# A change to a kernel

A Trainium2 kernel in raw Bass. Each change is traced through the code before it is run; then its result is given, and at the end why.

## The inputs

From the reference program:

~~~python
kernel_name = 'mk_flamingo_gated_d2_seqx_r4_f86d08'
~~~

The reference program's inputs, by name, type and shape:

~~~text
x: float32 [16, 100, 256]
ctx_768: float32 [16, 361, 192]
g_xattn: float32 [2]
g_ffn: float32 [2]
L0_xattn_Wq: float32 [256, 256]
L0_xattn_bq: float32 [256]
L0_xattn_Wk: float32 [192, 256]
L0_xattn_bk: float32 [256]
L0_xattn_Wv: float32 [192, 256]
L0_xattn_bv: float32 [256]
L0_xattn_W1: float32 [256, 512]
L0_xattn_b1: float32 [512]
L0_xattn_W2: float32 [512, 256]
L0_xattn_b2: float32 [256]
L0_ffn_Wq: float32 [256, 512]
L0_ffn_bq: float32 [512]
L0_ffn_bn_gamma: float32 [64]
L0_ffn_bn_beta: float32 [64]
L0_ffn_sub_key0: float32 [32, 32]
L0_ffn_sub_key1: float32 [32, 32]
L0_ffn_expert_down: float32 [256, 256]
L0_ffn_expert_up: float32 [256, 256]
L1_xattn_Wq: float32 [256, 512]
L1_xattn_Wk: float32 [192, 512]
L1_xattn_Wv: float32 [192, 512]
L1_xattn_Wo: float32 [512, 256]
L1_xattn_bo: float32 [256]
L1_ffn_w1: float32 [8, 256, 1024]
L1_ffn_w2: float32 [8, 1024, 256]
~~~

## The kernel

This version passes the check below. Parts that the changes do not touch are left out, as marked.

~~~python
from contextlib import ExitStack
import concourse.bass as bass
from concourse import mybir
F32 = mybir.dt.float32
BF16 = mybir.dt.bfloat16
F32R = mybir.dt.float32r
ALU = mybir.AluOpType
ACT = mybir.ActivationFunctionType
AX = mybir.AxisListType
B, S, D = 16, 100, 256
M, DC = 361, 192
DT = DC - 128
# ... lines 13 to 19 left out
TOP, NKEY, NEXP = 4, 32, 256
WK = B * 4
EPS = 1e-5
TINY = 1e-24
def program(nc, x, ctxT, g_xattn, g_ffn, Wq0, bq0, Wk0, bk0, Wv0, bv0, W1, b1, W2, b2, Wqf, bqf, gamma, beta,
            key0, key1, downT, up, Wq1, Wk1, Wv1, Wo1, bo1, w1T, w2, out):
    with ExitStack() as stack:
# ... lines 27 to 31 left out
        def bank(n, *dims, parts=128, dt=F32):
            size = 1
            for d in dims:
                size *= d
            ap = psum[0:parts, n, 0:size] if dt == F32 else psum[0:parts, n, :].bitcast(dt)[:, 0:size]
            if len(dims) == 1:
                return ap
            names = " ".join("abc"[:len(dims)])
            return ap.rearrange(f"p ({names}) -> p {names}", **{n: d for n, d in zip("abc", dims)})
# ... lines 41 to 59 left out
        xs = sb("xs", [S, B, D])
        hidden = sb("hidden", [S, B, NEXP])
        qall = sb("qall", [128, 4, B * S])
        qstat = sb("qstat", [128, 4, B, 6])
        prod = sb("prod", [128, 2, D])
# ... lines 65 to 67 left out
        xl = sb("xl", [S, 2, D]); xT = sb("xT", [128, 2, S]); xT2 = sb("xT2", [128, 2, S])
        mx = sb("mx", [S, H0]); parts = sb("parts", [S, 2, 96], BF16); mxb = sb("mxb", [96, 2, 8, S], BF16)
        oTp = sb("oTp", [128, 4, S]); rden = sb("rden", [S, H0]); o = sb("o", [S, HID]); oT = sb("oT", [128, 4, S])
# ... lines 71 to 75 left out
        downs = sb1("downs", [128, 2, NEXP])
        e1 = sb1("e1", [128, 4, D]); e2 = sb1("e2", [128, 4, D])
        qT = sb1("qT", [128, 2, S]); qm = sb1("qm", [128, 2, 2, S])
        qhi = sb1("qhi", [128, 2, 2, S], F32R); qlo = sb1("qlo", [128, 2, 2, S], F32R)
        khi = sb1("khi", [128, 2, MP], F32R); klo = sb1("klo", [128, 2, MP], F32R)
        qstack = sb1("qstack", [96, 2, 2, 4, 2, S], F32R); kstack = sb1("kstack", [96, 2, 2, 4, MP], F32R)
        v0 = sb1("v0", [128, 3, H0, 32])
        prob = sb1("prob", [128, 2, 3, 4, S])
        h = sb1("h", [S, HID]); hT = sb1("hT", [128, 4, S])
        loaded = sem("loaded"); x_loaded = sem("x_loaded"); ctx_loaded = sem("ctx_loaded"); e_loaded = sem("e_loaded")
        late_loaded = sem("late_loaded")
        zeroed = sem("zeroed"); selected = sem("selected"); gates_ready = sem("gates_ready"); consts_ready = sem("consts_ready")
        ring_full = [sem(f"ring_full{i}") for i in range(4)]
        ring_free = [sem(f"ring_free{i}") for i in range(4)]
        st_full = [sem(f"st_full{i}") for i in range(2)]
        st_free = [sem(f"st_free{i}") for i in range(2)]
        o_full = sem("o_full"); o_free = sem("o_free")
        tail_full = sem("tail_full"); tail_free = sem("tail_free")
        ln1_stat = sem("ln1_stat"); ln1_var = sem("ln1_var"); ln1_eps = sem("ln1_eps"); ln1_rstd = sem("ln1_rstd"); xl1_ready = sem("xl1_ready")
        ln2_stat = sem("ln2_stat"); ln2_var = sem("ln2_var"); ln2_eps = sem("ln2_eps"); ln2_rstd = sem("ln2_rstd"); xl2_ready = sem("xl2_ready")
        q_masked = sem("q_masked"); q_hi = sem("q_hi"); q_lo = sem("q_lo"); k_hi = sem("k_hi")
        qstack_loaded = sem("qstack_loaded"); kstack_loaded = sem("kstack_loaded"); padded = sem("padded")
        wparts_ready = sem("wparts_ready"); wstage_loaded = sem("wstage_loaded"); halves = sem("halves")
        ctx_hi = sem("ctx_hi"); ctx_lo = sem("ctx_lo"); ctx_mix = sem("ctx_mix")
        biased = sem("biased"); parts_hi = sem("parts_hi"); parts_ready = sem("parts_ready")
        rden_ready = sem("rden_ready"); qstat_done = sem("qstat_done"); mul_done = sem("mul_done")
        def need(eng, s, value):
# ... lines 103 to 112 stand in the diff
            order = RING if not isinstance(b, int) or b < B - 1 else [n for n in RING if n not in NEXT]
            i = order.index(name)
            return i % 4, b * (len(RING) // 4) + i // 4 + 1
        def stb(name, b):
# ... lines 117 to 123 stand in the diff
                step(i * 2 + 1, 1, True, True, True)
                step(i * 2 + 2, 0, True, True, True)
            step(B - 1, 1, True, True, False)
            step(B, 0, False, True, False)
        chunk = [slice(m, m + 128) for m in MSTART]
        PASSES = [(0, 0), (0, 1), (1, 0), (2, 2), (3, 3)]
        def split_hi(act, n, loaded_sem, hi):
            act.wait_ge(loaded_sem, 48 * n + 48)
            nc.scalar.activation(cparts[:, 0, :], ctx[:, 0, :], ACT.Identity).then_inc(hi, 1)
            nc.scalar.activation(cparts[:, 3, :], ctx[:, 1, :], ACT.Identity).then_inc(hi, 1)
        def split_lo(pool, n, hi, lo):
            pool.wait_ge(hi, 2 * n + 2)
            nc.gpsimd.tensor_tensor(cparts[:, 1, :], ctx[:, 0, :], cparts[:, 0, :].bitcast(F32), ALU.subtract).then_inc(lo, 1)
        def split_mix(dve, n, hi, mix):
            dve.wait_ge(hi, 2 * n + 2)
            nc.vector.scalar_tensor_tensor(cparts[:, 2, :], cparts[:, 3, :].bitcast(F32), negupper[:], ctx[:, 1, :], ALU.mult,
                                           ALU.add).then_inc(mix, 1)
        def load_context(eng, b, done):
            eng.dma_start(ctx[:, 0, 0:M], ctxT[b, 0:128, :]).then_inc(done, 16)
            for i in range(2):
                eng.dma_start(ctx[64 * i:64 * i + 64, 1, 0:M], ctxT[b, 128:DC, :]).then_inc(done, 16)
        wstage = qall[:].rearrange("p c n -> p (c n)")[:, 0:2 * 1536].rearrange("p (k n) -> p k n", k=2)
        with nc.Block() as block:
            @block.sync
            def _(sp):
# ... lines 149 to 170 left out
                sp.dma_start(downs[:], downT.rearrange("(k p) n -> p k n", p=128)).then_inc(loaded, 16)
# ... lines 172 to 177 left out
                def load_stacks(b, p):
                    bk, n = ring("k1", b - 1)
                    sp.wait_ge(ring_free[bk], n + 1)
# ... lines 181 to 193 left out
                def step(b, p, two_more):
                    bk, n = ring("prod", b)
# ... lines 196 to 202 left out
                with sp.Fori(0, (B - 2) // 2) as i:
                    step(i * 2, 0, True)
                    step(i * 2 + 1, 1, True)
                step(B - 2, 0, False)
# ... lines 207 to 209 left out
            def _(pool):
                for t in (ident, identb, samedim, parts, partmask):
                    nc.gpsimd.memset(t[:], 0.0).then_inc(zeroed, 1)
                for t in (quads, ones4, lastmask, v0):
# ... lines 214 to 245 left out
                select(v0[:, 2, :, :].rearrange("p h d -> p (h d)"), [[0, H0 * 32]], -OVERLAP, ALU.is_ge, 0.0)
# ... lines 247 to 260 left out
                def mask_queries(b):
                    bk, n = ring("q", b - 1)
                    pool.wait_ge(ring_free[bk], n + 1)
# ... lines 264 to 268 left out
                def step(b, p, attn, after, more):
                    if more:
                        root1(b + 1)
                        split_lo(pool, b + 1, ctx_hi, ctx_lo)
                    if after:
# ... lines 274 to 278 left out
                    if more:
# ... lines 280 to 287 left out
            def _(act):
# ... lines 289 to 292 left out
                nc.scalar.activation(wctx[:, 2, :], wstage[:, 1, :], ACT.Identity).then_inc(wparts_ready, 1)
                act.wait_ge(padded, 1)
                def drain_tail(name, b, dst, src, func=ACT.Copy):
                    act.wait_ge(tail_full, tail(name, b) + 1)
                    nc.scalar.activation(dst, src, func).then_inc(tail_free, 1)
                def round_keys(b, c):
                    bk, n = ring(f"k{c}", b - 1)
                    act.wait_ge(ring_full[bk], n + 1)
                    nc.scalar.activation(khi[:, c, :], bank(bk, MP), ACT.Identity, bias=bk0s[:, c:c + 1]).then_inc(k_hi, 1)
                def drain_xT(b):
                    bk, n = ring("xT", b - 1)
                    act.wait_ge(ring_full[bk], n + 1)
                    nc.scalar.activation(xT[:], bank(bk, 2, S), ACT.Copy).then_inc(ring_free[bk], 1)
                def round_queries(b):
                    act.wait_ge(q_masked, b + 1)
                    nc.scalar.activation(qhi[:], qm[:], ACT.Identity).then_inc(q_hi, 1)
                def step(b, p, attn, after, more):
                    t = b - 1
                    if after:
                        drain_tail("oT", t, oT[:, 0:2, :], bank(7, 2, S))
                    if more:
                        bk, n = ring("v2", b)
                        act.wait_ge(ring_full[bk], n + 1)
                        split_hi(act, b + 1, ctx_loaded, ctx_hi)
# ... lines 317 to 338 stand in the diff
                for c in range(2):
                    round_keys(0, c)
                drain_xT(0)
                round_queries(0)
                steps(act, step)
            @block.vector
            def _(dve):
                def carry():
                    nc.vector.memset(scratch[:], 0.0)
                dve.wait_ge(x_loaded, 16)
                dve.wait_ge(loaded, NLOADED)
                dve.wait_ge(consts_ready, 6)
                dve.wait_ge(selected, 16)
                dve.wait_ge(wparts_ready, 2)
                nc.vector.tensor_tensor(wctx[:, 1, :], wstage[:, 0, :], wctx[:, 0, :].bitcast(F32), ALU.subtract).then_inc(wparts_ready, 1)
                nc.vector.tensor_tensor(wctx[0:64, 3, :], wstage[0:64, 1, :], wctx[0:64, 2, :].bitcast(F32),
                                        ALU.subtract).then_inc(wparts_ready, 1)
                nc.vector.memset(wctx[64:128, 3, :].bitcast(F32), 0.0).then_inc(wparts_ready, 1)
                def norm(b, k, stat_sem, var_sem, rstd_sem, ready):
                    carry()
                    nc.vector.bn_stats(stat[:, k, :], xs[:, b, :]).then_inc(stat_sem, 1)
                    dve.wait_ge(stat_sem, b + 1)
                    carry()
                    nc.vector.bn_aggr(mv[:, k, :], stat[:, k, :]).then_inc(var_sem, 1)
# ... lines 363 to 366 left out
                def key_remainder(b, c):
                    bk, n = ring(f"k{c}", b - 1)
                    dve.wait_ge(k_hi, 2 * b + c + 1)
                    nc.vector.scalar_tensor_tensor(klo[:, c, :], bank(bk, MP), bk0s[:, c:c + 1], khi[:, c, :].bitcast(F32),
                                                   ALU.add, ALU.subtract).then_inc(ring_free[bk], 1)
                def bias_queries(b):
                    bk, n = ring("q", b - 1)
                    dve.wait_ge(ring_full[bk], n + 1)
                    nc.vector.tensor_tensor(qT[:], bank(bk, 2, S), bq0s[:].unsqueeze(2).broadcast_to([128, 2, S]),
                                            ALU.add).then_inc(ring_free[bk], 1)
                def step(b, p, attn, after, more):
                    t = b - 1
                    def drain_values(mc):
                        bk, n = ring(f"v{mc}", b)
                        dve.wait_ge(ring_full[bk], n + 1)
                        src = bank(bk, H0, D0)
                        if mc < 2:
                            nc.vector.tensor_tensor(v0[:, mc, :, 0:D0], src, bv0b[:].rearrange("p (h d) -> p h d", h=H0),
                                                    ALU.add).then_inc(ring_free[bk], 1)
                        else:
                            nc.vector.scalar_tensor_tensor(v0[:, mc, :, 0:D0], src, lastmask[:],
                                                           bv0m[:].rearrange("p (h d) -> p h d", h=H0), ALU.mult,
                                                           ALU.add).then_inc(ring_free[bk], 1)
                    def maxima(i):
                        bk, n = ring(f"s{i}", b)
# ... lines 392 to 399 stand in the diff
                        nc.vector.tensor_tensor(parts[:, c, 32:40], mx[:, 8 * c:8 * c + 8], parts[:, c, 0:8],
                                                ALU.subtract).then_inc(parts_ready, 1)
                    def spread(c):
                        dve.wait_ge(tail_full, tail(f"m{c}", t) + 1)
                        nc.vector.tensor_tensor(mxb[:, c, :, :],
                                                bank(7, S, parts=96, dt=BF16).unsqueeze(1).broadcast_to([96, 8, S]),
                                                partmask[:].unsqueeze(2).broadcast_to([96, 8, S]), ALU.mult).then_inc(tail_free, 1)
                    if attn:
                        drain_values(0)
                    if after:
                        dve.wait_ge(tail_full, tail("nat", t) + 1)
                        nat = bank(7, H0, 32, parts=S)
                        nc.vector.reciprocal(rden[:], nat[:, :, D0]).then_inc(rden_ready, 1)
                        dve.wait_ge(rden_ready, t + 1)
                        nc.vector.tensor_tensor(o[:, 0:D].rearrange("p (h d) -> p h d", h=H0), nat[:, :, 0:D0],
                                                rden[:].unsqueeze(2).broadcast_to([S, H0, D0]), ALU.mult).then_inc(tail_free, 1)
                    if attn:
                        drain_values(1)
                        drain_values(2)
                    if more:
                        norm(b + 1, 0, ln1_stat, ln1_var, ln1_rstd, xl1_ready)
                    if after:
                        dve.wait_ge(tail_full, tail("h", t) + 1)
                        nc.vector.tensor_tensor(h[:], bank(7, HID, parts=S), b1b[:], ALU.add).then_inc(tail_free, 1)
                    if more:
                        split_mix(dve, b + 1, ctx_hi, ctx_mix)
                        norm_apply(b + 1, 0, ln1_rstd, xl1_ready)
                    if attn:
                        bk, n = ring("prod", b)
                        dve.wait_ge(ring_full[bk], n + 1)
                        if isinstance(b, int) and b == 0:
                            nc.vector.tensor_copy(prod[:], bank(bk, 2, D)).then_inc(ring_free[bk], 1)
                        else:
                            nc.vector.tensor_tensor(prod[:], bank(bk, 2, D), prod[:], ALU.add).then_inc(ring_free[bk], 1)
                    if attn:
                        for i in range(4):
                            maxima(i)
                    if after:
                        dve.wait_ge(tail_full, tail("y", t) + 1)
                        dve.wait_ge(biased, t + 1)
                        nc.vector.scalar_tensor_tensor(xs[:, t, :], bank(7, D, parts=S), tgate[0:S, 0:1], xs[:, t, :],
                                                       ALU.mult, ALU.add).then_inc(tail_free, 1)
                        dve.wait_ge(tail_free, tail("y", t) + 1)
                        norm(t, 1, ln2_stat, ln2_var, ln2_rstd, xl2_ready)
                    if attn:
                        maxima(4)
                        maxima(5)
                    if after:
# ... lines 448 to 458 stand in the diff
                        maxima(8)
                        maxima(9)
                    if after:
                        dve.wait_ge(tail_full, tail("qf", t) + 1)
# ... lines 463 to 474 stand in the diff
                    if after:
                        dve.wait_ge(tail_free, tail("qf", t) + 1)
                        carry()
                        for c in range(4):
                            nc.vector.bn_stats(qstat[:, c, t, :], qall[:, c, bass.ts(t, S)]).then_inc(qstat_done, 1)
                split_mix(dve, 0, ctx_hi, ctx_mix)
                norm(0, 0, ln1_stat, ln1_var, ln1_rstd, xl1_ready)
                norm_apply(0, 0, ln1_rstd, xl1_ready)
                for c in range(2):
                    key_remainder(0, c)
                bias_queries(0)
                steps(dve, step)
            @block.tensor
            def _(pe):
                pe.wait_ge(loaded, NLOADED)
                pe.wait_ge(consts_ready, 6)
                pe.wait_ge(selected, 16)
                pe.wait_ge(wparts_ready, 5)
                def project(name, b, dst, pairs):
                    bk, n = ring(name, b)
                    need(pe, ring_free[bk], n)
                    for j in range(len(pairs)):
                        lhs, rhs = pairs[j]
                        last = nc.tensor.matmul(dst(bk), lhs, rhs, start=j == 0, stop=j == len(pairs) - 1)
# ... lines 499 to 504 left out
                def transpose_x(b):
                    bk, n = ring("xT", b - 1)
                    need(pe, ring_free[bk], n)
                    pe.wait_ge(xl1_ready, b + 1)
                    for k in range(2):
                        last = nc.tensor.transpose(bank(bk, 2, S)[:, k, :], xl[:, 0, 128 * k:128 * k + 128], ident[0:S, 0:S])
                    last.then_inc(ring_full[bk], 1)
                def queries(b):
                    xbk, xn = ring("xT", b - 1)
                    bk, n = ring("q", b - 1)
                    need(pe, ring_free[bk], n)
                    pe.wait_ge(ring_free[xbk], xn + 1)
                    for mo in range(2):
                        for k in range(2):
                            last = nc.tensor.matmul(bank(bk, 2, S)[:, mo, :], wq0[:, k, 128 * mo:128 * mo + 128], xT[:, k, :],
                                                    start=k == 0, stop=k == 1)
                    last.then_inc(ring_full[bk], 1)
                def step(b, p, attn, after, more):
                    t = b - 1
                    def open_tail(name):
                        need(pe, tail_free, tail(name, t))
                    def scores(*heads):
                        for i in heads:
                            bk, n = ring(f"s{i}", b)
                            need(pe, ring_free[bk], n)
                            c, hd = divmod(i, 8)
                            nc.tensor.matmul(bank(bk, MP, parts=S), qstack[:, p, c, hd // 2, hd % 2, :], kstack[:, p, c, hd // 2, :],
                                             start=True, stop=True).then_inc(ring_full[bk], 1)
                    def put_parts(c):
                        open_tail(f"m{c}")
                        pe.wait_ge(parts_ready, 2 * b + c + 1)
                        nc.tensor.transpose(bank(7, S, parts=96, dt=BF16), parts[:, c, :], identb[0:S, 0:S]).then_inc(tail_full, 1)
                    def tscores(i):
                        g, mc = divmod(i, 3)
                        c = g // 2
                        hs = slice(4 * (g % 2), 4 * (g % 2) + 4)
                        if mc == 0 and g % 2 == 0:
                            pe.wait_ge(tail_free, tail(f"m{c}", t) + 1)
                        k, n = stb(f"t{i}", b)
                        need(pe, st_free[k], n)
                        dst = bank(4 + k, 4 * S)
                        nc.tensor.matmul(dst, negones[:], mxb[:, c, hs, :].rearrange("p h s -> p (h s)"), start=True, stop=False)
                        for a in range(2):
                            q = 2 * (g % 2) + a
                            last = nc.tensor.matmul(dst[:, 2 * S * a:2 * S * a + 2 * S], kstack[:, p, c, q, chunk[mc]],
                                                    qstack[:, p, c, q, :, :].rearrange("p a s -> p (a s)"), start=False, stop=a == 1)
                        last.then_inc(st_full[k], 1)
                    def values(i):
                        g, mc = divmod(i, 3)
                        if i == 0:
                            need(pe, o_free, b)
                        k, n = stb(f"t{i}", b)
                        pe.wait_ge(st_free[k], n + 1)
                        for j in range(4):
                            last = nc.tensor.matmul(psum[32 * j:32 * j + 32, 6, g * S:(g + 1) * S], v0[:, mc, 4 * g + j, :],
                                                    prob[:, g % 2, mc, j, :], start=mc == 0, stop=mc == 2)
                        if i == 11:
                            last.then_inc(o_full, 1)
                    def values_of(mc):
                        project(f"v{mc}", b, lambda k: bank(k, D), [(cparts[:, x, chunk[mc]], wctx[:, w, VAL0]) for w, x in PASSES])
                    if attn:
                        values_of(0)
                    if after:
                        pe.wait_ge(o_free, t + 1)
                        open_tail("nat")
                        for g in range(4):
                            last = nc.tensor.transpose(bank(7, 4, 128, parts=S)[:, g, :], oTp[:, g, :], ident[:])
                        last.then_inc(tail_full, 1)
# ... lines 573 to 575 left out
                    if after:
                        open_tail("oT")
                        for k in range(2):
                            last = nc.tensor.transpose(bank(7, 2, S)[:, k, :], o[:, 128 * k:128 * k + 128], ident[0:S, 0:S])
                        last.then_inc(tail_full, 1)
                    def expert_product(mo):
                        bk, n = ring("prod", b)
                        if mo == 0:
                            pe.wait_ge(e_loaded, 32 * b + 32)
                            need(pe, ring_free[bk], n)
                        for k in range(4):
                            last = nc.tensor.matmul(bank(bk, 2, D)[:, mo, :], e1[:, k, 128 * mo:128 * mo + 128], e2[:, k, :],
                                                    start=k == 0, stop=k == 3)
                        if mo == 1:
                            last.then_inc(ring_full[bk], 1)
                    if attn:
                        expert_product(0)
                    if after:
                        open_tail("h")
                        for k in range(2):
                            last = nc.tensor.matmul(bank(7, HID, parts=S), oT[:, k, :], w1s[:, k, :], start=k == 0, stop=k == 1)
                        last.then_inc(tail_full, 1)
                    if attn:
                        expert_product(1)
                    if after:
                        open_tail("hT")
                        for k in range(4):
                            last = nc.tensor.transpose(bank(7, 4, S)[:, k, :], h[:, 128 * k:128 * k + 128], ident[0:S, 0:S])
                        last.then_inc(tail_full, 1)
                    if attn:
                        pe.wait_ge(kstack_loaded, 12 * 16 * (b + 1))
                        pe.wait_ge(qstack_loaded, 12 * 16 * (b + 1))
                        scores(0, 1, 2, 3)
                    if after:
                        open_tail("y")
                        for k in range(4):
# ... lines 612 to 618 stand in the diff
                        pe.wait_ge(xl2_ready, t + 1)
                        open_tail("x2T")
                        for k in range(2):
                            last = nc.tensor.transpose(bank(7, 2, S)[:, k, :], xl[:, 1, 128 * k:128 * k + 128], ident[0:S, 0:S])
                        last.then_inc(tail_full, 1)
# ... lines 624 to 629 stand in the diff
                        for mo in range(4):
                            for k in range(2):
                                last = nc.tensor.matmul(bank(7, 4, S)[:, mo, :], wqf[:, k, 128 * mo:128 * mo + 128], xT2[:, k, :],
# ... lines 633 to 662 stand in the diff
                    keys(0, c)
                transpose_x(0)
                queries(0)
                steps(pe, step)
        early.close()
        agg = sb("agg", [128, 4, 2]); mean = sb("mean", [128, 1]); dev = sb("dev", [128, 4]); spreads = sb("spreads", [128, 4])
        varq = sb("varq", [128, 1]); rstdq = sb("rstdq", [128, 1]); qscale = sb("qscale", [128, 1]); qshift = sb("qshift", [128, 1])
        keysq = sb("keysq", [128, NKEY]); keyn = sb("keyn", [128, 1]); keyr = sb("keyr", [128, 1])
        keyd = sb("keyd", [128, 128]); keyT = sb("keyT", [128, 128])
        ups = sb("ups", [128, 2, D]); wq1 = sb("wq1", [128, 2, HID]); wo1 = sb("wo1", [128, 4, D])
        weights_loaded = sem("weights_loaded"); agg_ready = sem("agg_ready"); mean_summed = sem("mean_summed"); bn_step = sem("bn_step")
        spread_summed = sem("spread_summed"); varq_ready = sem("varq_ready"); rstdq_ready = sem("rstdq_ready")
        rstdq_eps = sem("rstdq_eps"); keyn_ready = sem("keyn_ready"); keyr_ready = sem("keyr_ready"); keyd_ready = sem("keyd_ready")
        keyT_full = sem("keyT_full"); gelu_done = sem("gelu_done")
        with nc.Block() as block:
            @block.sync
            def _(sp):
                for w, src in ((ups, up), (wq1, Wq1), (wo1, Wo1)):
                    sp.dma_start(w[:], src.rearrange("(k p) n -> p k n", p=128)).then_inc(weights_loaded, 16)
                sp.wait_ge(weights_loaded, 3 * 16)
            @block.scalar
            def _(act):
                nc.scalar.activation(hidden[:], hidden[:], ACT.Gelu).then_inc(gelu_done, 1)
                act.wait_ge(gelu_done, 1)
# ... lines 687 to 733 left out
        kT1 = sb("kT1", [128, 4, M]); v1 = sb("v1", [128, 3, H1, D1]); qz1 = sb("qz1", [128, 4, 2, S])
# ... lines 735 to 740 left out
        prb = sb("prb", [S, 8, 2, NKEY]); outer = sb("outer", [S, 8, NEXP]); wt = sb("wt", [S, NEXP]); beyond = sb("beyond", [S, 1])
        gw = sb("gw", [S, NEXP]); gT = sb("gT", [128, 2, S])
# ... lines 743 to 755 left out
        A3 = {n: i for i, n in enumerate(["k0", "k1", "q", "k2", "k3", "v0", "v1", "v2"] + [f"s{i}" for i in range(H1)])}
        R3 = ["oT", "y", "x4T", "out"]
# ... lines 758 to 760 left out
        def f3(name, b):
            if not isinstance(b, int):
                return 7 + 5 * b + F3.index(name)
            uses = [(s, n) for s in range(-2, B) for n in F3 if (s < B - 2 if n in ("n2", "sc") else -1 <= s < B - 1)]
            return uses.index((b, name))
        def r3(name, t):
            return t * len(R3) + R3.index(name)
        def steps(eng, step):
# ... lines 769 to 771 left out
            with eng.Fori(1, B - 2) as b:
                step(b, True, True, True, True)
            step(B - 2, True, True, True, False)
            step(B - 1, True, True, False, False)
            step(B, False, True, False, False)
        with nc.Block() as block:
            @block.sync
            def _(sp):
# ... lines 780 to 788 left out
                with sp.Fori(1, B - 1) as b:
                    next_context(b + 1)
                    store(b - 1)
                store(B - 2)
                store(B - 1)
                sp.wait_ge(stored, 16 * B)
            @block.gpsimd
            def _(pool):
# ... lines 797 to 802 left out
                def step(b, attn, after, mix, choose):
# ... lines 804 to 817 left out
                    if after:
# ... lines 819 to 827 left out
            def _(act):
# ... lines 829 to 832 left out
                def step(b, attn, after, mix, choose):
# ... lines 834 to 840 left out
                    if after:
                        act.wait_ge(r_full, r3("oT", t) + 1)
                        nc.scalar.activation(oT[:], bank(7, 4, S), ACT.Copy).then_inc(r_free, 1)
                    if attn:
                        for c in range(2, 4):
                            drain(f"k{c}", b, kT1[:, c, :], lambda k: bank(k, M))
                        for mc in range(2):
                            drain(f"v{mc}", b, v1[:, mc, :, :], lambda k: bank(k, H1, D1), ACT.Identity)
                        drain("v2", b, v1[:, 2, :, :], lambda k: bank(k, H1, D1), ACT.Identity, scale=lastmask[:])
                    if mix:
                        split_hi(act, b + 1, ctx3_loaded, ctx3_hi)
                    def exponentials(*heads):
                        for h in heads:
                            if attn:
                                k, n = a3(f"s{h}", b)
                                act.wait_ge(negmax_ready, H1 * b + h + 1)
                                nc.scalar.activation(p1[:, h, :], bank(k, M, parts=S), ACT.Exp, bias=negmax[:, h:h + 1],
                                                     accum_out=den1[:, h:h + 1]).then_inc(a_free[k], 1)
# ... lines 859 to 863 left out
                    exponentials(0, 1)
                    if after:
                        act.wait_ge(r_full, r3("x4T", t) + 1)
                        nc.scalar.activation(xT2[:], bank(7, 2, S), ACT.Copy).then_inc(r_free, 1)
# ... lines 868 to 870 left out
                    exponentials(2)
                    for h in range(5):
                        drain_transposed(h)
                        exponentials(h + 3)
                    drain_transposed(5)
                    if mix:
                        act.wait_ge(f_full, f3("x3T", b) + 1)
                        nc.scalar.activation(xT[:], bank(6, 2, S), ACT.Copy).then_inc(f_free, 1)
# ... lines 879 to 884 left out
            def _(dve):
# ... lines 886 to 898 left out
                def step(b, attn, after, mix, choose):
                    t, m, f = b - 1, b + 1, b + 2
                    if after:
# ... lines 902 to 904 left out
                        nc.vector.tensor_tensor(o[:].rearrange("p (h d) -> p h d", h=H1), bank(5, H1, D1, parts=S),
# ... lines 906 to 930 left out
                    if after:
                        dve.wait_ge(r_full, r3("y", t) + 1)
                        dve.wait_ge(biased3, t + 1)
                        nc.vector.scalar_tensor_tensor(xs[:, t, :], bank(7, D, parts=S), tgate[0:S, 1:2], xs[:, t, :], ALU.mult,
# ... lines 935 to 937 left out
                    if choose:
                        dve.wait_ge(f_full, f3("n2", b) + 1)
                        nc.vector.tensor_scalar(n2s[:], bank(6, 16, parts=S), TINY, None, ALU.max).then_inc(f_free, 1)
                    if after:
                        norm_apply(t, 1, ln4_rstd, xl4_ready)
                    if mix:
                        dve.wait_ge(beyond_ready, m + 1)
                        dve.wait_ge(wt_ready, m + 1)
                        nc.vector.tensor_tensor(wt[:, NEXP - 1:NEXP], wt[:, NEXP - 1:NEXP], beyond[:], ALU.add).then_inc(wt_whole, 1)
                        dve.wait_ge(wt_whole, m + 1)
                        nc.vector.tensor_tensor(gw[:], wt[:], hidden[:, m, :], ALU.mult).then_inc(gw_ready, 1)
                    def maxima(*heads):
                        for i in heads:
                            if attn:
                                k, n = a3(f"s{i}", b)
                                dve.wait_ge(a_full[k], n + 1)
                                nc.vector.tensor_reduce(negmax[:, i:i + 1], bank(k, M, parts=S), AX.X, ALU.max,
                                                        negate=True).then_inc(negmax_ready, 1)
                    maxima(0, 1, 2)
                    if after:
                        dve.wait_ge(r_full, r3("out", t) + 1)
                        nc.vector.scalar_tensor_tensor(xs[:, t, :], bank(7, D, parts=S), tgate[0:S, 3:4], xs[:, t, :], ALU.mult,
                                                       ALU.add).then_inc(r_free, 1)
                    maxima(3)
                    if mix:
                        dve.wait_ge(f_full, f3("y2", b) + 1)
                        nc.vector.scalar_tensor_tensor(xs[:, m, :], bank(6, D, parts=S), tgate[0:S, 2:3], xs[:, m, :], ALU.mult,
# ... lines 965 to 967 left out
                    maxima(4)
                    if choose:
                        dve.wait_ge(f_full, f3("sc", b) + 1)
                        dve.wait_ge(rn_ready, f + 1)
                        nc.vector.tensor_tensor(score[:, :, 0:NKEY], bank(6, 16, NKEY, parts=S), rn[:].unsqueeze(2).broadcast_to([S, 16, NKEY]),
                                                ALU.mult).then_inc(f_free, 1)
                    maxima(5)
                    if mix:
                        norm_apply(m, 0, ln3_rstd, xl3_ready)
                    maxima(6)
                    if mix:
                        split_mix(dve, b + 1, ctx3_hi, ctx3_mix)
                    maxima(7)
# ... lines 981 to 993 left out
            def _(pe):
                def step(b, attn, after, mix, choose):
# ... lines 996 to 1004 left out
                    def values_of(mc):
                        project(f"v{mc}", lambda k: bank(k, HID), [(cparts[:, x, chunk[mc]], wctx[:, w, VAL1]) for w, x in PASSES])
                    def transposed(h):
                        if attn:
# ... lines 1009 to 1011 left out
                            for mc in range(3):
                                last = nc.tensor.transpose(bank(4, 3, S)[:, mc, :], p1[:, h, chunk[mc]], ident[0:S, 0:S])
                            last.then_inc(t_full, 1)
                    def attend(h):
                        if attn:
# ... lines 1017 to 1019 left out
                            for mc in range(3):
                                last = nc.tensor.matmul(bank(5, H1, D1, parts=S)[:, h, :], pT1[:, h, mc, :], v1[:, mc, h, :],
                                                        start=mc == 0, stop=mc == 2)
                            if h == H1 - 1:
                                last.then_inc(pv_full, 1)
                    def scores(h):
                        if attn:
                            k, n = a3(f"s{h}", b)
                            need(pe, a_free[k], n)
                            nc.tensor.matmul(bank(k, M, parts=S), qz1[:, h // 2, h % 2, :], kT1[:, h // 2, :], start=True,
                                             stop=True).then_inc(a_full[k], 1)
# ... lines 1031 to 1035 left out
                    if after:
                        need(pe, r_free, r3("oT", t))
# ... lines 1038 to 1041 left out
                    if attn:
# ... lines 1043 to 1045 left out
                        for mo in range(4):
                            for j in range(2):
                                last = nc.tensor.matmul(bank(k, 4, S)[:, mo, :], wq1[:, j, 128 * mo:128 * mo + 128], xT[:, j, :],
# ... lines 1049 to 1052 left out
                    if after:
                        need(pe, r_free, r3("y", t))
                        for k in range(4):
                            last = nc.tensor.matmul(bank(7, D, parts=S), oT[:, k, :], wo1[:, k, :], start=k == 0, stop=k == 3)
                        last.then_inc(r_full, 1)
                    if choose:
                        need(pe, f_free, f3("n2", b))
                        pe.wait_ge(qsq_ready, f + 1)
                        for c in range(4):
                            last = nc.tensor.matmul(bank(6, 4, 4, parts=S)[:, c, :], qsq[:, c, :], ones4[:], start=True, stop=True)
# ... lines 1063 to 1067 left out
                    scores(0)
                    scores(1)
                    if after:
# ... lines 1071 to 1081 left out
                    scores(2)
                    transposed(0)
                    if after:
                        need(pe, r_free, r3("out", t))
                        for k in range(2):
                            last = nc.tensor.matmul(bank(7, D, parts=S), xT2[:, k, :], prod[:, k, :], start=k == 0, stop=k == 1)
                        last.then_inc(r_full, 1)
                    scores(3)
                    transposed(1)
                    attend(0)
                    if mix:
                        need(pe, f_free, f3("y2", b))
                        for k in range(2):
                            last = nc.tensor.matmul(bank(6, D, parts=S), gT[:, k, :], ups[:, k, :], start=k == 0, stop=k == 1)
                        last.then_inc(f_full, 1)
                    scores(4)
                    transposed(2)
                    attend(1)
                    if choose:
                        need(pe, f_free, f3("sc", b))
                        for c in range(4):
                            last = nc.tensor.matmul(bank(6, 4, 128, parts=S)[:, c, :], qn[:, c, :], keyT[:], start=True, stop=True)
                        last.then_inc(f_full, 1)
                    scores(5)
                    transposed(3)
                    attend(2)
                    scores(6)
                    transposed(4)
                    attend(3)
                    scores(7)
# ... lines 1112 to 1129 left out
def kernel(**inputs):
# ... lines 1131 to 1134 left out
    laid = {n: _np.asarray(a) for n, a in inputs.items()}
# ... lines 1136 to 1139 left out
    laid["w1T"] = laid["L1_ffn_w1"].transpose(0, 2, 1).reshape(B, 128, 4, D)
    laid["w2"] = laid["L1_ffn_w2"].reshape(B, 128, 4, D)
# ... lines 1142 to 1147 left out
    args.append(nc.dram_tensor("out_0", (B, S, D), _mybir.dt.float32, kind="ExternalOutput").ap())
# ... lines 1149 to 1151 left out
~~~

## The check

Each version is built for the chip and then run in the instruction-level simulator with its race detector on. The run must end, and the outputs must be finite and agree with the reference within bounds. A version can fail by a data race, a semaphore race, a deadlock, NaN or inf, wrong values, a read of memory that it has not written, or a refusal by the build. The simulator fills memory that was never written with NaN and refuses most reads of bytes that still belong to an earlier tile. The race detector takes semaphore waits and drains, with what follows from them, as order. Queue order serves between TensorE's matmuls and transposes, except in the row-tile case below; on another engine it does not order a compute instruction's write after an earlier compute instruction's read, whatever the distance. It also counts as data races, when nothing orders them, two engines on one PSUM bank and 32-partition quadrant, reads included; two matmuls from different row tiles of one tiling mode into one bank and quadrant; and two Pool instructions in which different Q7 cores both read or both write the same 16 partitions, the cores being counted from each operand's start partition. A wait on an engine's compute instruction covers its earlier compute instructions. Most reads of SBUF or PSUM bytes last written under another tensor's name are refused, padding included.

## Change 1, to the kernel above

~~~diff
--- before.py
+++ after.py
@@ -103,10 +103,10 @@
             if not isinstance(value, int) or value > 0:
                 eng.wait_ge(s, value)
         NEXT = ["k0", "k1", "xT", "q"]
-        RING = ["v0", "v1", "v2", "prod", "s0", "s1", "s2", "s3", "s4", "s5", "s6", "s7", "k0", "k1", "s8", "s9", "s10", "s11",
-                "xT", "s12", "q", "s13", "s14", "s15"]
+        RING = ["v0", "v1", "v2", "prod", "s0", "s1", "s2", "s3", "s4", "s5", "xT", "s6", "q", "s7", "k0", "k1", "s8", "s9", "s10",
+                "s11", "s12", "s13", "s14", "s15"]
         ST = [f"t{i}" for i in range(12)]
-        TAIL = ["nat", "oT", "h", "hT", "y", "x2T", "qf", "down", "m0", "m1"]
+        TAIL = ["nat", "oT", "h", "hT", "y", "x2T", "m0", "qf", "down", "m1"]
         def ring(name, b):
             if isinstance(b, int) and b < 0:
                 return NEXT.index(name), 0
@@ -117,7 +117,10 @@
             i = ST.index(name)
             return i % 2, b * (len(ST) // 2) + i // 2
         def tail(name, t):
-            return t * len(TAIL) + TAIL.index(name) + 2
+            if isinstance(t, int) and t < 0:
+                return ["m0", "m1"].index(name)
+            order = TAIL if not isinstance(t, int) or t < B - 1 else [n for n in TAIL if n not in ("m0", "m1")]
+            return t * len(TAIL) + order.index(name) + 2
         def steps(eng, step):
             step(0, 0, True, False, True)
             with eng.Fori(0, (B - 2) // 2) as i:
@@ -317,22 +320,25 @@
                     if after:
                         drain_tail("hT", t, hT[:], bank(7, 4, S), ACT.Relu)
                     if more:
+                        drain_xT(b + 1)
                         round_keys(b + 1, 0)
                     if after:
                         drain_tail("x2T", t, xT2[:], bank(7, 2, S))
                     if more:
                         round_keys(b + 1, 1)
-                        drain_xT(b + 1)
-                    if after:
-                        drain_tail("down", t, hidden[:, t, :], bank(7, NEXP, parts=S))
-                    if attn:
-                        for i in range(12):
+                        round_queries(b + 1)
+                    def exponentials(*chunks):
+                        for i in chunks:
                             sb_, n = stb(f"t{i}", b)
                             act.wait_ge(st_full[sb_], n + 1)
                             nc.scalar.activation(prob[:, i // 3 % 2, i % 3, :, :], bank(4 + sb_, 4, S), ACT.Exp,
                                                  scale=D0 ** -0.5).then_inc(st_free[sb_], 1)
-                            if more and i == 2:
-                                round_queries(b + 1)
+                    if attn:
+                        exponentials(0, 1)
+                    if after:
+                        drain_tail("down", t, hidden[:, t, :], bank(7, NEXP, parts=S))
+                    if attn:
+                        exponentials(*range(2, 12))
                         act.wait_ge(o_full, b + 1)
                         nc.scalar.activation(oTp[:], bank(6, 4, S), ACT.Copy).then_inc(o_free, 1)
                 split_hi(act, 0, ctx_loaded, ctx_hi)
@@ -392,8 +398,8 @@
                         dve.wait_ge(ring_full[bk], n + 1)
                         nc.vector.reduce_max(mx[:, i:i + 1], bank(bk, M, parts=S), AX.X).then_inc(ring_free[bk], 1)
                     def split(c):
-                        for i in range(4):
-                            bk, n = ring(f"s{8 * c + 4 + i}", b)
+                        last_uses = dict(ring(f"s{8 * c + i}", b) for i in range(4, 8))
+                        for bk, n in last_uses.items():
                             dve.wait_ge(ring_free[bk], n + 1)
                         nc.vector.tensor_copy(parts[:, c, 0:8], mx[:, 8 * c:8 * c + 8]).then_inc(parts_hi, 1)
                         dve.wait_ge(parts_hi, 2 * b + c + 1)
@@ -448,11 +454,15 @@
                         norm_apply(t, 1, ln2_rstd, xl2_ready)
                     if attn:
                         maxima(6)
+                    if more:
+                        bias_queries(b + 1)
+                    if attn:
                         maxima(7)
+                        split(0)
                     if more:
                         key_remainder(b + 1, 0)
                     if attn:
-                        split(0)
+                        spread(0)
                     if more:
                         key_remainder(b + 1, 1)
                     if attn:
@@ -463,12 +473,7 @@
                         nc.vector.tensor_tensor(qall[:, :, bass.ts(t, S)], bank(7, 4, S), bqfs[:].unsqueeze(2).broadcast_to([128, 4, S]),
                                                 ALU.add).then_inc(tail_free, 1)
                     if attn:
-                        for i in range(10, 13):
-                            maxima(i)
-                        if more:
-                            bias_queries(b + 1)
-                        spread(0)
-                        for i in range(13, 16):
+                        for i in range(10, 16):
                             maxima(i)
                         split(1)
                         spread(1)
@@ -612,7 +617,15 @@
                             last = nc.tensor.matmul(bank(7, D, parts=S), hT[:, k, :], w2s[:, k, :], start=k == 0, stop=k == 3)
                         last.then_inc(tail_full, 1)
                     if attn:
-                        scores(4, 5, 6, 7)
+                        scores(4, 5)
+                    if more:
+                        transpose_x(b + 1)
+                    if attn:
+                        scores(6)
+                    if more:
+                        queries(b + 1)
+                    if attn:
+                        scores(7)
                     if more:
                         keys(b + 1, 0)
                     if after:
@@ -624,6 +637,7 @@
                     if more:
                         keys(b + 1, 1)
                     if attn:
+                        put_parts(0)
                         scores(8, 9)
                     if after:
                         open_tail("qf")
@@ -633,30 +647,18 @@
                                                         start=k == 0, stop=k == 1)
                         last.then_inc(tail_full, 1)
                     if attn:
-                        scores(10, 11)
-                    if more:
-                        transpose_x(b + 1)
-                    if after:
-                        open_tail("down")
-                        for k in range(2):
-                            last = nc.tensor.matmul(bank(7, NEXP, parts=S), xT2[:, k, :], downs[:, k, :], start=k == 0, stop=k == 1)
-                        last.then_inc(tail_full, 1)
-                    if attn:
-                        scores(12)
-                    if more:
-                        queries(b + 1)
-                    if attn:
-                        put_parts(0)
-                        scores(13, 14, 15)
+                        scores(10, 11, 12, 13, 14, 15)
                         for mc in range(3):
                             bk, n = ring(f"v{mc}", b)
                             pe.wait_ge(ring_free[bk], n + 1)
-                        for i in range(12):
+                        tscores(0)
+                        tscores(1)
+                    if attn:
+                        for i in range(2, 12):
                             if i == 4:
                                 put_parts(1)
                             tscores(i)
-                            if i >= 2:
-                                values(i - 2)
+                            values(i - 2)
                         values(10)
                         values(11)
                 for c in range(2):
~~~

### Trace

1. Hunks in order.
- RING is reordered: xT, s6, q, s7, k0, k1 now follow s5, which changes ring banks 0-3. TAIL is reordered: m0 goes before qf (bank 7, tail_full/tail_free).
- `tail` gets a case for t < 0 and a shortened order for t = B-1.
- ACT: drain_xT moves before round_keys(b+1, 0), and round_queries moves after round_keys(b+1, 1). Exponentials 0 and 1 come before the "down" drain, 2 to 11 after it.
- DVE split: the waits are collected per bank in a dict.
- DVE: bias_queries sits between maxima(6) and (7), split(0) before key_remainder 0, spread(0) between the remainders. maxima 10 to 15 run in one go.
- PE: scores(4, 5), transpose_x, scores(6), queries, scores(7), then keys 0.
- PE: put_parts(0) goes before scores(8, 9).
- PE: after "qf", the old transpose_x, "down", queries and put_parts blocks are removed. scores 10 to 15, tscores(0), tscores(1) and a loop over 2..11 remain.

2. Does the ring order match PE's fills? The indices give v0 to prod banks 0-3, s0-s3 banks 0-3, s4 0, s5 1, xT 2, s6 3, q 0, s7 1, k0 2, k1 3, s8-s11 0-3, s12-s15 0-3. PE fills s4, s5, xT, s6, q, s7, k0, k1, s8 and so on, in that order. There are still 24 entries, so each bank gets 6 uses per step and `b * (len(RING) // 4)` holds. For b = 15 the order has 20 names and NEXT is not filled. The ring is consistent.

3. Does step 0 (b = 0, t = -1, after False) run through? `tail("m0", -1)` is 0 and `tail("m1", -1)` is 1. PE fills s4 and s5, then xT into bank 2 once s2 is free. ACT reaches drain_xT(1) after its context split, with no tail to drain. PE's queries(1) waits on that drain and fills bank 0 after s4 is free. DVE runs maxima(6), bias_queries(1), maxima(7), split(0). PE's keys 0 needs xT freed in bank 2, and keys 1 needs s6 freed in bank 3. ACT rounds key 0, and DVE takes key_remainder 0. PE's put_parts(0) waits `parts_ready` 1, which split(0) gives. DVE's spread(0) waits tail_full 1, which put_parts(0) gives. scores(8) needs q freed, scores(10) needs k0 freed and scores(11) needs k1 freed; all are behind DVE instructions that can run. No cycle shows there. tail_full ends at 2 and tail_free at 2.

4. Does split still cover all eight maxima? For c = 0 the banks are s4 0, s5 1, s6 3, s7 1. The dict keeps s7's larger n for bank 1. s7's max is the last DVE reduction, and a wait on an engine's compute instruction covers its earlier compute instructions, so s0 to s6 are covered too. For c = 1 all four banks appear. Covered.

5. Does the earlier rounding overwrite qhi while it is still in use? PE's queries(b+1) comes after `pe.wait_ge(qstack_loaded, 12 * 16 * (b + 1))`. The new bias, mask and round all hang on that fill, so the stack DMAs of batch b have landed. The `xT` rewrite by drain_xT waits ring_full from a PE transpose that follows the previous queries. Both are ordered.

6. Does the tail sequence have a producer for each name? Step 1 (b = 1, t = 0) has these fills with required free counts: nat 2, oT 3, h 4, hT 5, y 6, x2T 7, m0 8, qf 9, down 10, m1 11. The PE code issues nat, oT, h, hT, y, x2T, put_parts(0) and qf, so tail_full goes 3, 4, 5, 6, 7, 8, 9, 10. The next lines are `scores(10, 11, 12, 13, 14, 15)`, the three waits on v0 to v2, `tscores(0)`, `tscores(1)`, then `if attn:` and `for i in range(2, 12):`. The block with `open_tail("down")` and the `xT2`-by-`downs` matmuls was deleted, and no added line brings it back. The short left-out stretch in the PE step (573 to 575) stands between the nat and oT tails, before xT2 of this batch exists, and the old down block was not there. The two consecutive `if attn:` blocks have nothing between them.

7. Who waits for it? ACT still executes `drain_tail("down", t, hidden[:, t, :], bank(7, NEXP, parts=S))` after `exponentials(0, 1)`. Its wait is tail_full >= tail("down", 0) + 1 = 8 + 2 + 1 = 11. tail_full stands at 10.

8. Could a later PE fill supply the eleventh increment, so that ACT drains wrong data instead? PE goes on: i = 2 needs exponential 0 done, and it is, then values(0) runs. i = 3 needs exponential 1, also done, then values(1) runs. At i = 4 `put_parts(1)` calls `open_tail("m1")`, which needs tail_free >= 11. tail_free has 2 from step 0, six for nat to x2T, one for m0 by spread(0) and one for qf by DVE: 10. The eleventh would be ACT's "down" drain, which itself waits for tail_full 11. PE's tscores(4) stands behind put_parts(1) in the queue. DVE stops in spread(1) for tail_full 12. So PE waits on ACT and ACT waits on PE for ever.

9. Does any other instruction raise either semaphore? tail_full is raised only by PE's tail fills. tail_free is raised by drain_tail, spread and the DVE tail drains (o, h, xs, qall), each once per name and all counted in step 8. Nothing fills the gap.

10. Remaining place: the t = B-1 order drops m0 and m1, leaving down at index 7; PE would not fill it there either. For t = 15 the indices nat to x2T are unchanged and qf becomes 6, consistent with the waits.

11. Weighing: the ring reorder, the split waits and the earlier query path close by the lines quoted. The missing "down" product is certain on every schedule and is met in step 1, the first trip of the first block's loop. The forecast is a hang, with ACT on tail_full 11 and PE on tail_free 11. No printed line gives an earlier race or bad read.

Verdict before the run: it deadlocks (chance of passing: 2 in 100).

### Result

The version deadlocked.

~~~text
DeadlockException: Deadlock detected!
simulate(): machine quiescent with 9 timeline(s) still parked — deadlock:
  Core 0: PE waits for ACT, ACT waits for PE.
  The program has branches, so an instruction said to be still to come may never run.
  Core 0: PE is stuck at I-1788 (RegisterAlu, just before kernel.py:541): tail_free (Sem124) is 10 and must be >= 11. ACT I-525 (Activation, kernel.py:300) adds 1 on each pass of its loop, and ACT is stuck in that loop at I-4323; 37 more instructions would add to it.
  Core 0: ACT is stuck at I-4323 (FusedRegOps, just before kernel.py:300): tail_full (Sem123) is 10 and must be >= 11. PE I-1600 (Matmult, kernel.py:576) adds 1 on each pass of its loop, and PE is stuck in that loop at I-1788; 33 more instructions would add to it.
  Core 0: PL is stuck at I-417 (TensorTensor, kernel.py:258): ln1_var (Sem126) is 3 and must be >= 4. DVE I-870 (BNStatsAggregate, kernel.py:368) adds 1 on each pass of its loop, and DVE is stuck in that loop at I-990; 1 more instruction would add to it.
  Core 0: DVE is stuck at I-990 (TensorTensor, kernel.py:410): tail_full (Sem123) is 10 and must be >= 12. PE I-1600 (Matmult, kernel.py:576) adds 1 on each pass of its loop, and PE is stuck in that loop at I-1788; 33 more instructions would add to it.
  Core 0: SP is 
~~~

## Trying a fix

Steps 6 to 8 found this fault: PE's tail_free at 10 against 11 and ACT's tail_full at 10 against 11 are the missing "down" fill. The repair must issue it after qf and before m1; after `tscores(1)` matches ACT's `exponentials(0, 1)`. No other tail lacks its fill.

~~~diff
--- before.py
+++ after.py
@@ -654,4 +654,9 @@
                         tscores(0)
                         tscores(1)
+                    if after:
+                        open_tail("down")
+                        for k in range(2):
+                            last = nc.tensor.matmul(bank(7, NEXP, parts=S), xT2[:, k, :], downs[:, k, :], start=k == 0, stop=k == 1)
+                        last.then_inc(tail_full, 1)
                     if attn:
                         for i in range(2, 12):
~~~

The fill raises tail_full to 11, ACT's drain raises tail_free to 11, and put_parts(1) can open m1. The block waits only for DVE's qf drain, which precedes maxima(10), so it adds no cycle. In step B the shortened order also ends qf, down. The next x2T fill follows these matmuls on PE, which protects xT2. The remaining risk is a second fault in the reordered query path, whose Pool lines are partly left out. Chance of passing: 88 in 100.

The patched version passed the check.

The pass confirms that the restored fill cures the fault; the patched version was not run on a chip. It gives up no part of the change. By the printed waits a place before `tscores(0)` would also serve (not run): the fill there still waits only for the qf drain, and PE needs the "down" drain only at `put_parts(1)`. The risk that the forecast saw in the partly left-out Pool lines did not show. No run tested the reordered hunks one by one.

## Why change 1 failed

The deciding rule comes from the code: `tail` counts every name of the order that holds for the step, so each must be filled once and drained once. Before the change PE filled "down" after `transpose_x(b + 1)`, which gave ACT's drain its partner. A chip would hang too (not run): the hang page of the Trainium skill names an unsatisfiable set of semaphore waits as a cause.

The trace in hindsight. The forecast was right, and steps 6 to 8 decided it. Step 6 leaned on left-out lines 573 to 575; the message settles that doubt, since the count stopped where the step said. The pass of the patched version agrees with steps 2 to 5 on the ring order, the split waits and the earlier query path, as far as the simulator goes. The failing run did not reach the last step of t = 15, on which step 10 remarks; the patched version ran through it.

To carry over. When blocks are moved within a counted producer and drain sequence, check off every name in the order list against one fill and one drain in the new code. A drain left without its fill blocks both sides when, as here, the next fill waits for that drain; where it does not, a later fill can supply the count and the drain can take the wrong data.
